# A change to a kernel

A Trainium2 kernel in raw Bass. Each change is traced through the code before it is run; then its result is given, and at the end why.

## The inputs

From the reference program:

~~~python
kernel_name = 'mk_audio_tower_d2_tok_aud1d512_r4_ba3caf'
~~~

The reference program's inputs, by name, type and shape:

~~~text
x: float32 [32, 80000]
L0_attn_fwd_Win: float32 [548, 128]
L0_attn_fwd_convw: float32 [288, 4]
L0_attn_fwd_convb: float32 [288]
L0_attn_fwd_dtbias: float32 [4]
L0_attn_fwd_Alog: float32 [4]
L0_attn_fwd_D: float32 [4]
L0_attn_fwd_normw: float32 [256]
L0_attn_fwd_Wout: float32 [128, 256]
L0_attn_bwd_Win: float32 [548, 128]
L0_attn_bwd_convw: float32 [288, 4]
L0_attn_bwd_convb: float32 [288]
L0_attn_bwd_dtbias: float32 [4]
L0_attn_bwd_Alog: float32 [4]
L0_attn_bwd_D: float32 [4]
L0_attn_bwd_normw: float32 [256]
L0_attn_bwd_Wout: float32 [128, 256]
L0_attn_proj_W: float32 [128, 256]
L0_attn_proj_b: float32 [128]
L0_attn_ln_g: float32 [128]
L0_attn_ln_b: float32 [128]
L0_ffn_gate_w: float32 [128, 8]
L0_ffn_gate_b: float32 [8]
L0_ffn_w1: float32 [8, 128, 512]
L0_ffn_b1: float32 [8, 512]
L0_ffn_w2: float32 [8, 512, 128]
L0_ffn_b2: float32 [8, 128]
L1_attn_Wq: float32 [128, 128]
L1_attn_Wk: float32 [128, 128]
L1_attn_bk: float32 [128]
L1_attn_Wv: float32 [128, 128]
L1_attn_pos: float32 [16, 8]
L1_ffn_input_patterns: float32 [512, 128]
L1_ffn_process_input_weights: float32 [256, 512]
L1_ffn_process_values: float32 [256, 64]
L1_ffn_output_input_weights: float32 [512, 64]
L1_ffn_output_patterns: float32 [512, 128]
~~~

## The kernel

This version passes the check below. Parts that the changes do not touch are left out, as marked.

~~~python
from contextlib import ExitStack
import numpy as np
import concourse.bass as bass
from concourse import mybir
ALU = mybir.AluOpType
ACT = mybir.ActivationFunctionType
F32 = mybir.dt.float32
U32 = mybir.dt.uint32
AX = mybir.AxisListType
P = 128
HOP = 128
L = 626
REAL = 625
TILES = 5
W = TILES * P
NS = 16
NH = 4
HD = 64
CH = 6
Q = 105
S = CH * Q
WIN = NS + Q
SC = Q + 1
PAD = 20
UW = PAD + W + 4
TAPS = 4
BC = 48
CW = 2 * P + BC
E = 8
BATCHES = E * TILES // 4
KB = 4
AW = 8
TAIL = AW - 1
NI, NP_, NO = 512, 256, 512
K1, K2, K3 = 64, 128, 64
EPS = 1e-5
GONE = -3.0e38
HQ = S // 2
HALF_UNITS = 20
LAYOUT = [
    ("ident", P), ("dct", P), ("scan_src", NH * SC), ("live", 1), ("mean256", 1), ("iota8", E),
    ("dtb", 2 * CH * NH), ("alog", 2 * CH * NH), ("wdt", 2 * NH), ("wz", 2 * 2 * P),
    ("convb", 6), ("dskip", 4), ("normw", 4), ("projb", P), ("lng", P), ("lnb", P),
    ("gate_w", E), ("gate_b", E), ("b1", E * KB), ("b2", P), ("tail", AW * TAIL), ("pos", AW), ("bk", 1),
# ... lines 45 to 48 left out
SETUP = [("wconv", 2 * CW), ("convw", 2 * TAPS * CW), ("wout", 4 * P), ("projT", 2 * P)]
AT, COLS, SETUP_COLS = {}, 0, 0
# ... lines 51 to 55 left out
    SETUP_COLS += _n
COUNTS = dict(
    x_in=32, xT_ps=1, xT_sb=1, h_ps=1, h_sb=1, var1=3, rstd1=3, u_done=1, uT_ps=1, u_sb=1,
    dt_ps=1, dt_arg=4, dt_act=3, proj_ps=HALF_UNITS, proj_sb=HALF_UNITS,
    dab_ps=12, scanned=12, mix_ps=12, m_done=12, xw_done=12, hs_sb=12, state_in=12, y_ps=12, y_tmp=12, y_gated=2, y_sq=2,
    o_ps=1, ub=1, r_norm=1, attn_scaled=2, h1_done=1,
    var2=3, rstd2=3, u2_done=1, u2T_ps=1, u2T_sb=1, gate_ps=1, gate_arg=1, gate_exp=1,
    gate_done=1, gT_ps=1, gT_sb=1, b2_ps=1, acc_done=BATCHES + 1, hid_ps=2 * E * KB, hid_sb=2 * E * KB, exp_ps=BATCHES,
    u3_done=1, u3T_ps=1, u3T_sb=1, qkv_ps=6, qkv_sb=6, lg_max=1, lg_done=1, lg_exp=1, den_tree=2, den_done=1, weighted=1, val_tree=4, att_done=1,
    attT_ps=1, h3_done=1, u4_done=1, u4T_ps=1, u4T_sb=1,
    h3_kept=1, a1_ps=5, a1_sb=5, sel1=5, s1T_ps=5, s1T_sb=5, a2_ps=5, a2_sb=5, top2=5, e2=5, sel2=5,
    wT_ps=5, wT_sb=5, agg_ps=5, agg_sb=5, a3_ps=5, a3_sb=5, sel3=5, oT_ps=5, oT_sb=5, fin_ps=5, out_sb=5, out_dma=32,
)
PE_ORDER = ("1333322332212222222222222122222223112232232222232222223222332222232222222322222223222222222112222223"
            "2332313113111312321222222311111111111311311113111111111111111311111311111311111111111111111111111131"
            "111111311112111113111113311311133332")
ACT_ORDER = ("1333322321222222222222222222222222222232222213222222232222222223222222222222222233112332212222222232"
             "2222222222222222222322222222222222222333332222222222222223333313113111331111123222222111111131311113"
             "1131111111111111112331131111311113131111332")
DVE_ORDER = ("2333223231333232333333123331211333233333233323333323333333233321233333333333323331111311111311112111"
             "311111311131111333311112111121111332111131111332333311333")
POOL_ORDER = ("231122112112211212122111111211113")
def merged(order, *stages):
    for digit in order:
        stage = stages[int(digit) - 1]
        if stage is not None:
            next(stage, None)
def last_expert(i):
    return (4 * i + 3) // TILES
class Signal:
    def __init__(self, sem, per):
        self.s, self.per = sem, per
    def __call__(self, b, k):
        return b * self.per + (k + 1)
def audio_tower(nc, NB, consts_d, setup_d, x_d, out_d):
    ctx = ExitStack()
    with ctx:
        def sb(name, shape, dt=F32):
            return ctx.enter_context(nc.sbuf_tensor(name, shape, dt))
        def ps(name, n):
            return ctx.enter_context(nc.psum_tensor(name, [P, n], F32))
        G = {n: Signal(ctx.enter_context(nc.semaphore(n)), c) for n, c in COUNTS.items()}
        weights_in = ctx.enter_context(nc.semaphore("weights_in"))
        setup_done = ctx.enter_context(nc.semaphore("setup_done"))
        fused_ps = ctx.enter_context(nc.semaphore("fused_ps"))
        link1, link2, link3 = (ctx.enter_context(nc.semaphore(f"link{i + 1}")) for i in range(3))
        alog_held = ctx.enter_context(nc.semaphore("alog_held"))
        a_exp = ctx.enter_context(nc.semaphore("a_exp"))
        pool_setup = ctx.enter_context(nc.semaphore("pool_setup"))
        cst = sb("cst", [P, COLS])
        hid = sb("hid", [P, 2, KB, W])
        def c(name, rows=P):
            at, n = AT[name]
            return cst[0:rows, at:at + n]
        def staged(name):
            at, n = AT[name]
            return hid[:].rearrange("p a j w -> p (a j w)")[:, at:at + n]
        ident = c("ident")
# ... lines 114 to 116 left out
        skip = sb("skip", [P, 4, P])
        zero1 = sb("zero1", [P, 1, 1])
# ... lines 119 to 122 left out
        h = sb("h", [P, TILES, P])
        stats = [sb(f"stats{i}", [P, TILES, 6]) for i in range(2)]
        mv = [sb(f"mv{i}", [P, TILES, 2]) for i in range(2)]
        vare = [sb(f"vare{i}", [P, 10]) for i in range(2)]
        rstd = [sb(f"rstd{i}", [P, 10]) for i in range(2)]
        u = sb("u", [P, TILES, P])
        xT = u[:].rearrange("p t d -> p (t d)")
        ub = sb("ub_t", [P, TILES, P])
        u_fm = sb("u_fm", [P, 2, UW])
        dtw = sb("dtw", [WIN, 5, 2 * CH * NH])
        dts = sb("dts", [WIN, 2 * CH, NH])
        dtA = sb("dtA", [WIN, 2 * CH * NH])
        dA = sb("dA", [WIN, 2 * CH, NH])
        xs4 = sb("xs", [P, 2, 2, NS + S])[:]
        zs4 = sb("zs", [P, 2, 2, W])[:]
        xs, zs, ysq = [xs4[:, d] for d in range(2)], [zs4[:, d, :, 0:S] for d in range(2)], [zs4[:, d] for d in range(2)]
        Bw = [sb(f"Bw{d}", [NS, CH, WIN]) for d in range(2)]
        Cs = [sb(f"Cs{d}", [NS, S]) for d in range(2)]
        Hs = [sb(f"Hs{d}", [NS, 2 * P]) for d in range(2)]
        Lt = [sb(f"Lt{d}", [WIN, NH, SC]) for d in range(2)]
        Mt = [sb(f"Mt{d}", [WIN, NH, Q]) for d in range(2)]
        Xw = [sb(f"Xw{d}", [WIN, NH, HD]) for d in range(2)]
        BL = [sb(f"BL{d}", [WIN, NH, NS]) for d in range(2)]
        yg = sb("yg", [P, 4, W])
        h2 = sb("h2", [P, TILES, P])
        un = sb("un", [P, TILES, P])
# ... lines 149 to 172 left out
        pS, pM, pD = ps("pS", 3 * 512), ps("pM", 3 * 512), ps("pD", 2 * 512)
        B0, B1, B2 = 0, 512, 1024
        def tok(t):
            return slice(t * P, (t + 1) * P)
        def tap(d, i, lo, n):
            at = PAD + lo + i - (TAPS - 1)
            return u_fm[:, d, at:at + n]
# ... lines 180 to 182 left out
        def weights_of(d, unit):
            if unit < 3:
                lo, n = ((2 * P, BC), (0, P), (P, P))[unit]
                return [(wconv[:, d, i, lo:lo + n], i) for i in range(TAPS)]
            z = c("wz").rearrange("p (d g n) -> p d g n", d=2, g=2)
            return [(z[:, d, unit - 3, :], TAPS - 1)]
        block = ctx.enter_context(nc.Block())
        @block.sync
        def _(sp):
# ... lines 192 to 198 left out
            def load(b):
                sp.wait_ge(G["xT_ps"].s, G["xT_ps"](b, 0))
                xb = x_d[bass.ds(b, 1), :, :]
                sp.dma_start(x_sb[:, 0:4, :], xb[:, 0:4 * P, :].rearrange("o (t p) d -> p (o t) d", p=P)).then_inc(G["x_in"].s, 16)
                sp.dma_start(x_sb[0:REAL - 4 * P, 4, :], xb[:, 4 * P:REAL, :].rearrange("o p d -> p (o d)")).then_inc(G["x_in"].s, 16)
            def store(b):
                sp.wait_ge(G["out_sb"].s, G["out_sb"](b, TILES))
                o = out_d[bass.ds(b, 1), :, :]
                sp.dma_start(o[:, 0:4 * P, :].rearrange("o (t p) d -> p (o t) d", p=P), hk[:, 0:4, :]).then_inc(G["out_dma"].s, 16)
                sp.dma_start(o[:, 4 * P:L, :].rearrange("o p d -> p (o d)"), hk[0:L - 4 * P, 4, :]).then_inc(G["out_dma"].s, 16)
            for b in range(3):
                load(b)
            with sp.Fori(3, NB) as b:
                load(b)
                store(b - 3)
            for b in range(NB - 3, NB):
                store(b)
            sp.wait_ge(G["out_dma"].s, NB * 32 + 1)
        def first(b):
            return isinstance(b, int) and b == 0
        def run(engine, order, stage1, stage2, stage3):
            merged(order, stage1(engine, 0), None, None)
            merged(order, stage1(engine, 1), stage2(engine, 0), None)
            with engine.Fori(2, NB) as b:
                merged(order, stage1(engine, b), stage2(engine, b - 1), stage3(engine, b - 2))
            merged(order, None, stage2(engine, NB - 1), stage3(engine, NB - 2))
            merged(order, None, None, stage3(engine, NB - 1))
        def normalized(pool, i, k, b, dst, src):
            var, rs = G[f"var{i + 1}"], G[f"rstd{i + 1}"]
            pool.wait_ge(var.s, var(b, k))
            nc.gpsimd.tensor_tensor(rstd[i][:, 0:TILES], vare[i][:, 0:TILES], mhalf[:, 0:TILES], ALU.pow).then_inc(rs.s, 1)
            pool.wait_ge(rs.s, rs(b, k))
            nc.gpsimd.tensor_tensor(tick_pool[:], zero1[:, 0, :], zero1[:, 0, :], ALU.add)
            for t in range(TILES):
                last = nc.gpsimd.tensor_scalar(dst[:, t, :], src[:, t, :], mv[i][:, t, 0:1], rstd[i][:, t:t + 1], ALU.subtract, ALU.mult)
            return last
        def pool_stage1(pool, b):
            normalized(pool, 0, 1, b, u, h).then_inc(G["u_done"].s, 1)
            yield
            pool.wait_ge(G["u_done"].s, G["u_done"](b, 1))
            pool.wait_ge(G["r_norm"].s, G["r_norm"](b, 0))
            nc.gpsimd.tensor_tensor(ub[:], u[:], c("projb").unsqueeze(1).broadcast_to((P, TILES, P)), ALU.add).then_inc(G["ub"].s, 1)
            for k in range(2 * CH):
                ch, d = divmod(k, 2)
                yield
                pool.wait_ge(G["xw_done"].s, G["xw_done"](b, k + 1))
                if ch:
                    pool.wait_ge(G["hs_sb"].s, G["hs_sb"](b, k - 1))
                zeros = zero1[0:NS, 0, :].broadcast_to((NS, 2 * P))
                src = Hs[d][:] if ch else zeros
                nc.gpsimd.tensor_tensor(Xw[d][0:NS].rearrange("p h e -> p (h e)"), src, zeros, ALU.add).then_inc(G["state_in"].s, 1)
            yield
            for d in range(2):
                if d:
                    yield
                else:
                    pool.wait_ge(G["o_ps"].s, G["o_ps"](b, 0))
                pool.wait_ge(G["y_tmp"].s, G["y_tmp"](b, 11 + d))
                pool.wait_ge(G["proj_sb"].s, G["proj_sb"](b, HALF_UNITS))
                dst = yg[:, 2 * d:2 * d + 2, 0:L] if d == 0 else yg[:, 2 * d:2 * d + 2, L - 1::-1]
                nc.gpsimd.tensor_tensor(dst, xs[d][:, :, 0:L], zs[d][:, :, 0:L], ALU.mult).then_inc(G["y_gated"].s, 1)
            yield
            pool.wait_ge(G["var1"].s, G["var1"](b, 2))
            nc.gpsimd.tensor_tensor(rstd[0][:], vare[0][:], mhalf[:], ALU.pow).then_inc(G["rstd1"].s, 1)
            yield
            normalized(pool, 0, 3, b, u, ub).then_inc(G["r_norm"].s, 1)
            pool.wait_ge(G["r_norm"].s, G["r_norm"](b, 1))
            nc.gpsimd.tensor_tensor(u[:], u[:], c("lng").unsqueeze(1).broadcast_to((P, TILES, P)), ALU.mult).then_inc(G["attn_scaled"].s, 1)
            yield
            pool.wait_ge(G["attn_scaled"].s, G["attn_scaled"](b, 1))
            nc.gpsimd.tensor_tensor(u[:], u[:], c("lnb").unsqueeze(1).broadcast_to((P, TILES, P)), ALU.add).then_inc(G["attn_scaled"].s, 1)
            yield
            pool.wait_ge(G["attn_scaled"].s, G["attn_scaled"](b, 2))
            nc.gpsimd.tensor_tensor(h[:], h[:], u[:], ALU.add).then_inc(G["h1_done"].s, 1)
# ... lines 273 to 302 left out
        def pool_stage3(pool, b):
            pool.wait_ge(G["h3_done"].s, G["h3_done"](b, 1))
            pool.wait_ge(G["out_dma"].s, G["out_dma"](b, 0))
            nc.gpsimd.tensor_tensor(hk[:], h2[:], zero1[:].broadcast_to((P, TILES, P)), ALU.add).then_inc(G["h3_kept"].s, 1)
            yield
        @block.gpsimd
        def _(pool):
            nc.gpsimd.memset(x_sb[:, 4, :], 0.0)
            nc.gpsimd.memset(u_fm[:], 0.0)
            nc.gpsimd.memset(zero1[:], 0.0)
            nc.gpsimd.memset(mhalf[:], -0.5)
            nc.gpsimd.memset(xs4[:, :, :, 0:NS], 0.0)
            nc.gpsimd.memset(yg[:, :, L:W], 0.0)
            nc.gpsimd.memset(q[:, W:], 0.0)
            nc.gpsimd.memset(v[:, W:], 0.0).then_inc(pool_setup, 1)
            run(pool, POOL_ORDER, pool_stage1, pool_stage2, pool_stage3)
        def pe_stage1(pe, b):
# ... lines 320 to 327 left out
                last = nc.tensor.matmul(pS[:, tok(t)], xT[:, tok(t)], c("dct"), start=True, stop=True)
# ... lines 329 to 342 left out
            for n in range(HALF_UNITS):
# ... lines 344 to 346 left out
                if n == 2:
                    pe.wait_ge(G["dt_arg"].s, G["dt_arg"](b, 1))
                if n >= 3:
                    pe.wait_ge(G["proj_sb"].s, G["proj_sb"](b, n - 2))
                blocks = weights_of(d, unit)
                rows = BC if unit == 0 else P
                for j, (wt, i) in enumerate(blocks):
                    last = nc.tensor.matmul(pS[0:rows, 512 * (n % 3):512 * (n % 3) + HQ], wt, tap(d, i, half * HQ, HQ),
                                            start=(j == 0), stop=(j == len(blocks) - 1))
                last.then_inc(G["proj_ps"].s, 1)
            def spread(k):
                ch, d = divmod(k, 2)
                yield
                if k:
                    pe.wait_ge(G["scanned"].s, G["scanned"](b, k))
                for hh in reversed(range(NH)):
                    last = nc.tensor.transpose(pS[0:WIN, hh * SC:hh * SC + WIN],
                                               dA[:, d * CH + ch, hh:hh + 1].broadcast_to((WIN, WIN)), ident[0:WIN, 0:WIN])
                last.then_inc(G["dab_ps"].s, 1)
                yield
                if k:
                    pe.wait_ge(G["m_done"].s, G["m_done"](b, k))
                nc.tensor.matmul(pS[0:WIN, B1:B1 + Q], Bw[d][:, ch, :], Cs[d][:, ch * Q:(ch + 1) * Q], start=True, stop=True)
                for g in range(2):
                    nc.tensor.transpose(pS[0:WIN, B1 + 112 + g * P:B1 + 112 + (g + 1) * P], xs[d][:, g, ch * Q:ch * Q + WIN], ident)
                nc.tensor.transpose(pS[0:WIN, B1 + 368:B1 + 368 + NS], Bw[d][:, ch, :], ident[0:NS, 0:NS]).then_inc(G["mix_ps"].s, 1)
            def combine(k):
                ch, d = divmod(k, 2)
                yield
                pe.wait_ge(G["m_done"].s, G["m_done"](b, k + 1))
                pe.wait_ge(G["state_in"].s, G["state_in"](b, k + 1))
                if k:
                    pe.wait_ge(G["y_tmp"].s, G["y_tmp"](b, k))
                    pe.wait_ge(G["hs_sb"].s, G["hs_sb"](b, k))
                for g in range(2):
                    y = pS[:, B2 + g * Q:B2 + (g + 1) * Q]
                    nc.tensor.matmul(y, skip[:, 2 * d + g, :], xs[d][:, g, NS + ch * Q:NS + (ch + 1) * Q], start=True, stop=False)
                    for r in range(2):
                        hh = 2 * g + r
                        nc.tensor.matmul(y[r * HD:(r + 1) * HD], Xw[d][:, hh, :], Mt[d][:, hh, :], start=False, stop=True)
                for hh in range(NH):
                    lo = B2 + 2 * Q + hh * HD
                    last = nc.tensor.matmul(pS[0:NS, lo:lo + HD], BL[d][:, hh, :], Xw[d][:, hh, :], start=True, stop=True)
                last.then_inc(G["y_ps"].s, 1)
            for k in range(2 * CH):
                yield
                if k == 0:
                    pe.wait_ge(G["proj_sb"].s, G["proj_sb"](b, HALF_UNITS))
                    pe.wait_ge(G["dt_arg"].s, G["dt_arg"](b, 4))
                yield from spread(k)
                yield
                yield from combine(k)
            yield
            pe.wait_ge(G["y_tmp"].s, G["y_tmp"](b, 12))
            pe.wait_ge(G["hs_sb"].s, G["hs_sb"](b, 12))
            for d in range(2):
                if d:
                    yield
                pe.wait_ge(G["y_gated"].s, G["y_gated"](b, d + 1))
                for t in range(TILES):
                    for g in range(2):
# ... lines 408 to 415 left out
                        last = nc.tensor.matmul(pS[:, at:at + 1], ysq[d][:, g, tok(t)], c("mean256"), start=(g == 0), stop=(g == 1))
# ... lines 417 to 564 left out
        def act_stage1(act, b):
# ... lines 566 to 588 left out
            for n in range(HALF_UNITS):
# ... lines 590 to 592 left out
                lo = half * HQ
                yield
                act.wait_ge(G["proj_ps"].s, G["proj_ps"](b, n + 1))
                if unit == 0:
                    nc.scalar.activation(Bw[d][:, half * CH // 2:(half + 1) * CH // 2, NS:WIN], px[0:NS].rearrange("p (c t) -> p c t", c=CH // 2),
                                         ACT.Silu, bias=cb[0:NS, d, 2:3])
                    last = nc.scalar.activation(Cs[d][:, lo:lo + HQ], px[32:32 + NS], ACT.Silu, bias=cb[32:32 + NS, d, 2:3])
                elif unit < 3:
                    last = nc.scalar.activation(xs[d][:, unit - 1, NS + lo:NS + lo + HQ], px, ACT.Silu, bias=cb[:, d, unit - 1:unit])
                else:
                    last = nc.scalar.activation(zs[d][:, unit - 3, lo:lo + HQ], px, ACT.Silu)
                last.then_inc(G["proj_sb"].s, 1)
            for k in range(2 * CH):
                yield
                ch, d = divmod(k, 2)
                act.wait_ge(G["y_ps"].s, G["y_ps"](b, k + 1))
                nc.scalar.copy(xs[d][:, :, ch * Q:(ch + 1) * Q], pS[:, B2:B2 + 2 * Q].rearrange("p (g t) -> p g t", g=2)).then_inc(G["y_tmp"].s, 1)
                act.wait_ge(G["state_in"].s, G["state_in"](b, k + 1))
                nc.scalar.copy(Hs[d][:], pS[0:NS, B2 + 2 * Q:B2 + 2 * Q + 2 * P]).then_inc(G["hs_sb"].s, 1)
            yield
            for d in range(2):
                yield
                act.wait_ge(G["y_gated"].s, G["y_gated"](b, d + 1))
                nc.scalar.square(ysq[d], yg[:, 2 * d:2 * d + 2]).then_inc(G["y_sq"].s, 1)
        def act_stage2(act, b):
            act.wait_ge(G["u2T_ps"].s, G["u2T_ps"](b, 1))
            nc.scalar.copy(uT[:], pM[:, 0:W]).then_inc(G["u2T_sb"].s, 1)
            yield
            act.preload_act_table_set("natural_log_exp_and_others")
# ... lines 622 to 687 left out
        def _(act):
# ... lines 689 to 691 left out
            nc.scalar.activation(nega[:], nega[:], ACT.Exp).then_inc(a_exp, 1)
            for d in range(2):
                for ch in range(CH):
                    last = nc.scalar.copy(Bw[d][:, ch, 0:NS], ident[0:NS, 0:NS])
            last.then_inc(a_exp, 1)
            run(act, ACT_ORDER, act_stage1, act_stage2, act_stage3)
        def linker(dve, sem):
            n = [0]
            def link(ins, lag=0):
                n[0] += 1
                ins.then_inc(sem, 1)
                if n[0] > lag:
                    dve.wait_ge(sem, n[0] - lag)
            return link
        def moments(link, i, src, var):
# ... lines 707 to 709 left out
            for t in range(TILES):
                last = nc.vector.bn_aggr(mv[i][:, t, :], stats[i][:, t, :])
            link(last)
            nc.vector.tensor_scalar(vare[i][:, 0:TILES], mv[i][:, :, 1], EPS, None, ALU.add).then_inc(var.s, 1)
        def dve_stage1(dve, b):
            link = linker(dve, link1)
            dve.wait_ge(G["h_sb"].s, G["h_sb"](b, 1))
            moments(link, 0, h, G["var1"])
            yield
            dve.wait_ge(G["dt_ps"].s, G["dt_ps"](b, 1))
            ND = 2 * CH * NH
            link(nc.vector.tensor_tensor(dtw[:, 0, :], pS[0:WIN, B2:B2 + ND], c("dtb", WIN), ALU.add))
            nc.vector.scalar_tensor_tensor(dtw[:, 1, :], dtw[:, 0, :], -1.0, dtw[:, 0, :], ALU.mult, ALU.max).then_inc(G["dt_arg"].s, 1)
            yield
            dve.wait_ge(G["dt_act"].s, G["dt_act"](b, 1))
            nc.vector.tensor_scalar(dtw[:, 2, :], dtw[:, 1, :], 1.0, None, ALU.add).then_inc(G["dt_arg"].s, 1)
            yield
            dve.wait_ge(G["dt_arg"].s, G["dt_arg"](b, 2))
            link(nc.vector.tensor_scalar(dtw[:, 4, :], dtw[:, 2, :], -1.0, None, ALU.add))
            link(nc.vector.tensor_tensor(dtw[:, 1, :], dtw[:, 1, :], dtw[:, 4, :], ALU.subtract))
            link(nc.vector.reciprocal(dtw[:, 4, :], dtw[:, 2, :]))
            link(nc.vector.tensor_tensor(dtw[:, 1, :], dtw[:, 1, :], dtw[:, 4, :], ALU.mult))
            yield
            dve.wait_ge(G["dt_act"].s, G["dt_act"](b, 2))
            link(nc.vector.tensor_tensor(dtw[:, 1, :], dtw[:, 1, :], dtw[:, 3, :], ALU.add))
            dflat = dts[:].rearrange("p c h -> p (c h)")
            link(nc.vector.scalar_tensor_tensor(dflat, dtw[:, 0, :], 0.0, dtw[:, 1, :], ALU.max, ALU.add))
            nc.vector.scalar_tensor_tensor(dtA[:], dflat, 2.0 ** -20, nega[0:WIN, :], ALU.mult, ALU.mult).then_inc(G["dt_arg"].s, 1)
            yield
            dve.wait_ge(G["dt_act"].s, G["dt_act"](b, 3))
            nc.vector.tensor_scalar(dA[:].rearrange("p c h -> p (c h)"), dtA[:], c("live", WIN), None, ALU.mult).then_inc(G["dt_arg"].s, 1)
            def scan(k):
                ch, d = divmod(k, 2)
                yield
                dve.wait_ge(G["dab_ps"].s, G["dab_ps"](b, k + 1))
                nc.vector.tensor_tensor_scan(Lt[d][:].rearrange("p h t -> p (h t)"), pS[0:WIN, NS - 1:NS - 1 + NH * SC],
                                             c("scan_src", WIN), 0.0, ALU.mult, ALU.add).then_inc(G["scanned"].s, 1)
                yield
                dve.wait_ge(G["mix_ps"].s, G["mix_ps"](b, k + 1))
                nc.vector.tensor_tensor(Xw[d][:], pS[0:WIN, B1 + 112:B1 + 368].rearrange("p (h e) -> p h e", h=NH),
                                        dts[:, d * CH + ch, :].unsqueeze(2).broadcast_to((WIN, NH, HD)), ALU.mult).then_inc(G["xw_done"].s, 1)
                yield
                dve.wait_ge(G["scanned"].s, G["scanned"](b, k + 1))
                nc.vector.tensor_tensor(BL[d][:], Lt[d][:, :, SC - 1:SC].broadcast_to((WIN, NH, NS)),
                                        pS[0:WIN, B1 + 368:B1 + 368 + NS].unsqueeze(1).broadcast_to((WIN, NH, NS)), ALU.mult)
                nc.vector.tensor_tensor(Mt[d][:], Lt[d][:, :, 1:SC],
                                        pS[0:WIN, B1:B1 + Q].unsqueeze(1).broadcast_to((WIN, NH, Q)), ALU.mult).then_inc(G["m_done"].s, 1)
            for k in range(2 * CH):
                yield
                yield from scan(k)
            yield
            dve.wait_ge(G["o_ps"].s, G["o_ps"](b, 1))
            nc.vector.tensor_scalar(vare[0][:], pS[:, 2 * W:2 * W + 10], EPS, None, ALU.add).then_inc(G["var1"].s, 1)
            yield
            dve.wait_ge(G["ub"].s, G["ub"](b, 1))
            dve.wait_ge(G["rstd1"].s, G["rstd1"](b, 2))
            for d in range(2):
                for t in range(TILES):
                    k = d * TILES + t
                    last = nc.vector.scalar_tensor_tensor(ub[:, t, :], pS[:, tok(k)], rstd[0][:, k:k + 1], ub[:, t, :], ALU.mult, ALU.add)
                link(last)
            moments(link, 0, ub, G["var1"])
            dve.sem_clear(link1)
# ... lines 773 to 797 left out
                link(nc.vector.tensor_tensor(lgt[:, 4 + j], c("iota8").unsqueeze(1).broadcast_to(wide),
                                             lgt[:, 3, :, j:j + 1].broadcast_to(wide), ALU.is_equal))
# ... lines 800 to 849 left out
            def places(spare):
                return [work[:, 0, :], work[:, 1, :], a2[:, spare:spare + 2, :].rearrange("p t n -> p (t n)")]
# ... lines 852 to 926 left out
def constants():
    k = np.arange(HOP)[:, None].astype(np.float64)
    t = np.arange(HOP)[None, :].astype(np.float64)
    D = np.cos(np.pi * (2.0 * t + 1.0) * k / (2.0 * HOP))
    scale = np.full((HOP, 1), np.sqrt(2.0 / HOP))
    scale[0, 0] = np.sqrt(1.0 / HOP)
    dct = (scale * D).astype(np.float32).T
    src = np.zeros((WIN, NH, SC), np.float32)
    src[:NS, :, 0] = 1.0
    for j in range(NS, WIN):
        src[j, :, j - NS + 1] = 1.0
    live = np.zeros((WIN, 1), np.float32)
    live[NS:] = 1.0
    tail = np.zeros((P, AW, TAIL), np.float32)
    for w in range(AW):
        tail[:, w, TAIL - w:] = GONE
    return dict(ident=np.eye(P, dtype=np.float32), dct=dct, scan_src=src, live=live, mean256=np.full((P, 1), 1 / 256, np.float32),
                iota8=np.tile(np.arange(E, dtype=np.float32), (P, 1)), tail=tail)
def laid_out(a):
    rows = lambda v: np.broadcast_to(np.asarray(v).reshape(1, -1), (P, v.size))
    o = {}
    dirs = ("fwd", "bwd")
    w = [a[f"L0_attn_{d}_Win"] for d in dirs]
    cw = [a[f"L0_attn_{d}_convw"] for d in dirs]
    cb = [a[f"L0_attn_{d}_convb"] for d in dirs]
    o["dtb"] = rows(np.concatenate([np.tile(a[f"L0_attn_{d}_dtbias"], CH) for d in dirs]))
    o["alog"] = rows(np.concatenate([np.tile(a[f"L0_attn_{d}_Alog"], CH) for d in dirs]))
    o["wdt"] = np.concatenate([x[544:548].T for x in w], 1)
    o["wz"] = np.concatenate([x[0:256].T for x in w], 1)
    def bc(x):
        gap = np.zeros(x.shape[:-1] + (NS,), x.dtype)
        return np.concatenate([x[..., 0:272], gap, x[..., 272:288]], -1)
    o["wconv"] = np.concatenate([bc(x[256:544].T) for x in w], 1)
    o["convw"] = rows(np.stack([bc(x.T) for x in cw]))
    cbl = np.zeros((P, 2, 3), np.float32)
    for d in range(2):
        cbl[:, d, 0], cbl[:, d, 1] = cb[d][0:128], cb[d][128:256]
        cbl[0:NS, d, 2], cbl[32:32 + NS, d, 2] = cb[d][256:272], cb[d][272:288]
    o["convb"] = cbl
    o["dskip"] = np.stack([np.repeat(a[f"L0_attn_{d}_D"], HD).reshape(2, P) for d in dirs]).reshape(4, P).T
    o["normw"] = np.stack([a[f"L0_attn_{d}_normw"].reshape(2, P) for d in dirs]).reshape(4, P).T
    o["wout"] = np.concatenate([a[f"L0_attn_{d}_Wout"] for d in dirs], 1)
    pw = a["L0_attn_proj_W"]
    o["projT"] = np.concatenate([pw[:, 0:P].T, pw[:, P:].T], 1)
    o["projb"], o["lng"], o["lnb"] = rows(a["L0_attn_proj_b"]), rows(a["L0_attn_ln_g"]), rows(a["L0_attn_ln_b"])
    o["gate_w"], o["gate_b"] = a["L0_ffn_gate_w"], rows(a["L0_ffn_gate_b"])
    o["b1"] = a["L0_ffn_b1"].reshape(E * KB, P).T
    o["b2"] = a["L0_ffn_b2"]
    o["w1"] = a["L0_ffn_w1"].transpose(1, 0, 2)
    o["w2"] = a["L0_ffn_w2"].reshape(E, KB, P, P).transpose(2, 0, 1, 3)
    o["pos"] = np.tile(a["L1_attn_pos"], (8, 1))
    o["bk"] = a["L1_attn_bk"].reshape(P, 1)
    o["wq"], o["wk"], o["wv"] = a["L1_attn_Wq"], a["L1_attn_Wk"], a["L1_attn_Wv"]
    o["ipT"] = a["L1_ffn_input_patterns"].T
    o["pwT"] = a["L1_ffn_process_input_weights"].T.reshape(4, P, NP_).transpose(1, 0, 2)
    o["pv"] = a["L1_ffn_process_values"].reshape(2, P, HD).transpose(1, 0, 2)
    o["owT"] = a["L1_ffn_output_input_weights"].T
    o["op"] = a["L1_ffn_output_patterns"].reshape(4, P, P).transpose(1, 0, 2)
    return o
def packed(parts, layout, cols):
    out = np.zeros((P, cols), np.float32)
    for name, n in layout:
        at = AT[name][0]
        v = parts[name]
        v = v.reshape(v.shape[0], -1)
        out[0:v.shape[0], at:at + n] = v
    return out
def kernel(**inputs):
    from concourse import bacc
    from concourse.bass_utils import run_bass_kernel_spmd
    a = {k: np.asarray(v) for k, v in inputs.items()}
    NB = a["x"].shape[0]
    nc = bacc.Bacc("TRN2", target_bir_lowering=False, num_devices=1)
    parts = {**constants(), **laid_out(a)}
    consts, setup = packed(parts, LAYOUT, COLS), packed(parts, SETUP, SETUP_COLS)
    x = np.ascontiguousarray(a["x"]).reshape(NB, REAL, HOP)
    cd = nc.dram_tensor("in_weights", consts.shape, F32, kind="ExternalInput").ap()
    sd = nc.dram_tensor("in_setup", setup.shape, F32, kind="ExternalInput").ap()
    xd = nc.dram_tensor("in_x", x.shape, F32, kind="ExternalInput").ap()
    od = nc.dram_tensor("out", (NB, L, P), F32, kind="ExternalOutput").ap()
    audio_tower(nc, NB, cd, sd, xd, od)
    r = run_bass_kernel_spmd(nc, [{"in_weights": consts, "in_setup": setup, "in_x": x}], core_ids=[0])
    return r.results[0]["out"]
~~~

## The check

Each version is built for the chip and then run in the instruction-level simulator with its race detector on. The run must end, and the outputs must be finite and agree with the reference within bounds. A version can fail by a data race, a semaphore race, a deadlock, NaN or inf, wrong values, a read of memory that it has not written, or a refusal by the build. The simulator fills memory that was never written with NaN and refuses most reads of bytes that still belong to an earlier tile. The race detector takes semaphore waits and drains, with what follows from them, as order. Queue order serves between TensorE's matmuls and transposes, except in the row-tile case below; on another engine it does not order a compute instruction's write after an earlier compute instruction's read, whatever the distance. It also counts as data races, when nothing orders them, two engines on one PSUM bank and 32-partition quadrant, reads included; two matmuls from different row tiles of one tiling mode into one bank and quadrant; and two Pool instructions in which different Q7 cores both read or both write the same 16 partitions, the cores being counted from each operand's start partition. A wait on an engine's compute instruction covers its earlier compute instructions. Most reads of SBUF or PSUM bytes last written under another tensor's name are refused, padding included.

## Change 1, to the kernel above

~~~diff
--- before.py
+++ after.py
@@ -21,6 +21,8 @@
 S = CH * Q
 WIN = NS + Q
 SC = Q + 1
+SE = SC + NS
+RING = 4
 PAD = 20
 UW = PAD + W + 4
 TAPS = 4
@@ -37,8 +39,10 @@
 GONE = -3.0e38
 HQ = S // 2
 HALF_UNITS = 20
+DA_UNIT = 8
+DA_AT = 352
 LAYOUT = [
-    ("ident", P), ("dct", P), ("scan_src", NH * SC), ("live", 1), ("mean256", 1), ("iota8", E),
+    ("ident", P), ("dct", P), ("scan_src", NH * SE), ("live", 2), ("mean256", 1), ("iota8", E),
     ("dtb", 2 * CH * NH), ("alog", 2 * CH * NH), ("wdt", 2 * NH), ("wz", 2 * 2 * P),
     ("convb", 6), ("dskip", 4), ("normw", 4), ("projb", P), ("lng", P), ("lnb", P),
     ("gate_w", E), ("gate_b", E), ("b1", E * KB), ("b2", P), ("tail", AW * TAIL), ("pos", AW), ("bk", 1),
@@ -56,8 +60,8 @@
     SETUP_COLS += _n
 COUNTS = dict(
     x_in=32, xT_ps=1, xT_sb=1, h_ps=1, h_sb=1, var1=3, rstd1=3, u_done=1, uT_ps=1, u_sb=1,
-    dt_ps=1, dt_arg=4, dt_act=3, proj_ps=HALF_UNITS, proj_sb=HALF_UNITS,
-    dab_ps=12, scanned=12, mix_ps=12, m_done=12, xw_done=12, hs_sb=12, state_in=12, y_ps=12, y_tmp=12, y_gated=2, y_sq=2,
+    dt_ps=1, dt_arg=3, dt_act=3, dA_ps=1, dA_sb=1, dA_out=16, ab0=48, ab1=48, ab2=48, ab3=48, proj_ps=HALF_UNITS, proj_sb=HALF_UNITS,
+    scanned=12, mix_ps=12, m_done=12, y_ps=12, y_tmp=12, y_gated=2, pad_zero=1, y_sq=2,
     o_ps=1, ub=1, r_norm=1, attn_scaled=2, h1_done=1,
     var2=3, rstd2=3, u2_done=1, u2T_ps=1, u2T_sb=1, gate_ps=1, gate_arg=1, gate_exp=1,
     gate_done=1, gT_ps=1, gT_sb=1, b2_ps=1, acc_done=BATCHES + 1, hid_ps=2 * E * KB, hid_sb=2 * E * KB, exp_ps=BATCHES,
@@ -66,15 +70,15 @@
     h3_kept=1, a1_ps=5, a1_sb=5, sel1=5, s1T_ps=5, s1T_sb=5, a2_ps=5, a2_sb=5, top2=5, e2=5, sel2=5,
     wT_ps=5, wT_sb=5, agg_ps=5, agg_sb=5, a3_ps=5, a3_sb=5, sel3=5, oT_ps=5, oT_sb=5, fin_ps=5, out_sb=5, out_dma=32,
 )
-PE_ORDER = ("1333322332212222222222222122222223112232232222232222223222332222232222222322222223222222222112222223"
-            "2332313113111312321222222311111111111311311113111111111111111311111311111311111111111111111111111131"
-            "111111311112111113111113311311133332")
-ACT_ORDER = ("1333322321222222222222222222222222222232222213222222232222222223222222222222222233112332212222222232"
-             "2222222222222222222322222222222222222333332222222222222223333313113111331111123222222111111131311113"
-             "1131111111111111112331131111311113131111332")
-DVE_ORDER = ("2333223231333232333333123331211333233333233323333323333333233321233333333333323331111311111311112111"
-             "311111311131111333311112111121111332111131111332333311333")
-POOL_ORDER = ("231122112112211212122111111211113")
+PE_ORDER = ("13333322321222222222222323223223222232322222222322222222233232222222222222222223222222222222222323233333"
+            "31232322222213111333111111111111111111111111111111111111131111111111111111111111111111111113111111111111"
+            "11311331311233233")
+ACT_ORDER = ("33331222222232322122222222222222322322232222232223222232222222222222222222222322222222233333332222222222"
+             "22222222222222222222222222222222233322222222222222223333333313232222223331311111111211111111111111111111"
+             "11111111111111111111311111311131332")
+DVE_ORDER = ("23332323323333332333323333323332333233333323333333323333233333233123233333321311133333323132311111111111"
+             "1211111113111133333331221333")
+POOL_ORDER = ("332112222222221112111")
 def merged(order, *stages):
     for digit in order:
         stage = stages[int(digit) - 1]
@@ -87,7 +91,7 @@
         self.s, self.per = sem, per
     def __call__(self, b, k):
         return b * self.per + (k + 1)
-def audio_tower(nc, NB, consts_d, setup_d, x_d, out_d):
+def audio_tower(nc, NB, consts_d, setup_d, x_d, out_d, rows_d):
     ctx = ExitStack()
     with ctx:
         def sb(name, shape, dt=F32):
@@ -123,6 +127,7 @@
         h = sb("h", [P, TILES, P])
         stats = [sb(f"stats{i}", [P, TILES, 6]) for i in range(2)]
         mv = [sb(f"mv{i}", [P, TILES, 2]) for i in range(2)]
+        nmean = [sb(f"nmean{i}", [P, TILES]) for i in range(2)]
         vare = [sb(f"vare{i}", [P, 10]) for i in range(2)]
         rstd = [sb(f"rstd{i}", [P, 10]) for i in range(2)]
         u = sb("u", [P, TILES, P])
@@ -131,18 +136,19 @@
         u_fm = sb("u_fm", [P, 2, UW])
         dtw = sb("dtw", [WIN, 5, 2 * CH * NH])
         dts = sb("dts", [WIN, 2 * CH, NH])
-        dtA = sb("dtA", [WIN, 2 * CH * NH])
-        dA = sb("dA", [WIN, 2 * CH, NH])
-        xs4 = sb("xs", [P, 2, 2, NS + S])[:]
+        dtA_wide = sb("dtA", [WIN, P])
+        dtA = dtA_wide[:, 0:2 * CH * NH]
+        dAT = sb("dAT", [2 * CH * NH, SE])
+        ab = [sb(f"ab{i}", [WIN, NH, SE]) for i in range(RING)]
+        xs_all = sb("xs", [P, 2, 2, CH + 1, WIN])
+        xs4 = xs_all[:].rearrange("p d g c t -> p d g (c t)")
+        states = xs_all[:].rearrange("p d g c t -> p (d g) c t")[:, :, :, 0:NS]
         zs4 = sb("zs", [P, 2, 2, W])[:]
         xs, zs, ysq = [xs4[:, d] for d in range(2)], [zs4[:, d, :, 0:S] for d in range(2)], [zs4[:, d] for d in range(2)]
         Bw = [sb(f"Bw{d}", [NS, CH, WIN]) for d in range(2)]
-        Cs = [sb(f"Cs{d}", [NS, S]) for d in range(2)]
-        Hs = [sb(f"Hs{d}", [NS, 2 * P]) for d in range(2)]
-        Lt = [sb(f"Lt{d}", [WIN, NH, SC]) for d in range(2)]
-        Mt = [sb(f"Mt{d}", [WIN, NH, Q]) for d in range(2)]
+        Cs = [sb(f"Cs{d}", [NS, CH, WIN]) for d in range(2)]
+        Mt = [sb(f"Mt{d}", [WIN, NH, WIN]) for d in range(2)]
         Xw = [sb(f"Xw{d}", [WIN, NH, HD]) for d in range(2)]
-        BL = [sb(f"BL{d}", [WIN, NH, NS]) for d in range(2)]
         yg = sb("yg", [P, 4, W])
         h2 = sb("h2", [P, TILES, P])
         un = sb("un", [P, TILES, P])
@@ -206,11 +212,24 @@
                 o = out_d[bass.ds(b, 1), :, :]
                 sp.dma_start(o[:, 0:4 * P, :].rearrange("o (t p) d -> p (o t) d", p=P), hk[:, 0:4, :]).then_inc(G["out_dma"].s, 16)
                 sp.dma_start(o[:, 4 * P:L, :].rearrange("o p d -> p (o d)"), hk[0:L - 4 * P, 4, :]).then_inc(G["out_dma"].s, 16)
+            def spread_decays(b):
+                sp.wait_ge(G["dA_sb"].s, G["dA_sb"](b, 1))
+                sp.wait_ge(G["scanned"].s, G["scanned"](b, 0))
+                sp.dma_start(rows_d.rearrange("k (h t) -> (k h) t", h=NH), dAT[:]).then_inc(G["dA_out"].s, 16)
+                sp.wait_ge(G["dA_out"].s, G["dA_out"](b, 16))
+                for k in range(2 * CH):
+                    ch, d = divmod(k, 2)
+                    at = d * CH + ch
+                    sp.wait_ge(G["m_done"].s, G["m_done"](b, max(k + 1 - RING, 0)))
+                    sp.dma_start(ab[k % RING][:].rearrange("p h t -> p (h t)"),
+                                 rows_d[at:at + 1, :].broadcast_to((WIN, NH * SE))).then_inc(G[f"ab{k % RING}"].s, 16)
             for b in range(3):
                 load(b)
+                spread_decays(b)
             with sp.Fori(3, NB) as b:
                 load(b)
                 store(b - 3)
+                spread_decays(b)
             for b in range(NB - 3, NB):
                 store(b)
             sp.wait_ge(G["out_dma"].s, NB * 32 + 1)
@@ -230,7 +249,7 @@
             pool.wait_ge(rs.s, rs(b, k))
             nc.gpsimd.tensor_tensor(tick_pool[:], zero1[:, 0, :], zero1[:, 0, :], ALU.add)
             for t in range(TILES):
-                last = nc.gpsimd.tensor_scalar(dst[:, t, :], src[:, t, :], mv[i][:, t, 0:1], rstd[i][:, t:t + 1], ALU.subtract, ALU.mult)
+                last = nc.gpsimd.tensor_scalar(dst[:, t, :], src[:, t, :], nmean[i][:, t:t + 1], rstd[i][:, t:t + 1], ALU.add, ALU.mult)
             return last
         def pool_stage1(pool, b):
             normalized(pool, 0, 1, b, u, h).then_inc(G["u_done"].s, 1)
@@ -238,15 +257,6 @@
             pool.wait_ge(G["u_done"].s, G["u_done"](b, 1))
             pool.wait_ge(G["r_norm"].s, G["r_norm"](b, 0))
             nc.gpsimd.tensor_tensor(ub[:], u[:], c("projb").unsqueeze(1).broadcast_to((P, TILES, P)), ALU.add).then_inc(G["ub"].s, 1)
-            for k in range(2 * CH):
-                ch, d = divmod(k, 2)
-                yield
-                pool.wait_ge(G["xw_done"].s, G["xw_done"](b, k + 1))
-                if ch:
-                    pool.wait_ge(G["hs_sb"].s, G["hs_sb"](b, k - 1))
-                zeros = zero1[0:NS, 0, :].broadcast_to((NS, 2 * P))
-                src = Hs[d][:] if ch else zeros
-                nc.gpsimd.tensor_tensor(Xw[d][0:NS].rearrange("p h e -> p (h e)"), src, zeros, ALU.add).then_inc(G["state_in"].s, 1)
             yield
             for d in range(2):
                 if d:
@@ -255,8 +265,14 @@
                     pool.wait_ge(G["o_ps"].s, G["o_ps"](b, 0))
                 pool.wait_ge(G["y_tmp"].s, G["y_tmp"](b, 11 + d))
                 pool.wait_ge(G["proj_sb"].s, G["proj_sb"](b, HALF_UNITS))
-                dst = yg[:, 2 * d:2 * d + 2, 0:L] if d == 0 else yg[:, 2 * d:2 * d + 2, L - 1::-1]
-                nc.gpsimd.tensor_tensor(dst, xs[d][:, :, 0:L], zs[d][:, :, 0:L], ALU.mult).then_inc(G["y_gated"].s, 1)
+                for g in range(2):
+                    for c0, c1, n in ((0, CH - 1, Q), (CH - 1, CH, L - (CH - 1) * Q)):
+                        dst = yg[:, 2 * d + g, :] if d == 0 else yg[:, 2 * d + g, L - 1::-1]
+                        last = nc.gpsimd.tensor_tensor(dst[:, c0 * Q:c0 * Q + (c1 - c0) * n].rearrange("p (c t) -> p c t", t=n),
+                                                       xs_all[:, d, g, c0:c1, NS:NS + n],
+                                                       zs[d][:, g, c0 * Q:c0 * Q + (c1 - c0) * n].rearrange("p (c t) -> p c t", t=n), ALU.mult)
+                last.then_inc(G["y_gated"].s, 1)
+            nc.gpsimd.memset(states, 0.0).then_inc(G["pad_zero"].s, 1)
             yield
             pool.wait_ge(G["var1"].s, G["var1"](b, 2))
             nc.gpsimd.tensor_tensor(rstd[0][:], vare[0][:], mhalf[:], ALU.pow).then_inc(G["rstd1"].s, 1)
@@ -311,7 +327,10 @@
             nc.gpsimd.memset(u_fm[:], 0.0)
             nc.gpsimd.memset(zero1[:], 0.0)
             nc.gpsimd.memset(mhalf[:], -0.5)
-            nc.gpsimd.memset(xs4[:, :, :, 0:NS], 0.0)
+            nc.gpsimd.memset(dtA_wide[:], 0.0)
+            nc.gpsimd.memset(dAT[:, 0:1], 0.0)
+            nc.gpsimd.memset(dAT[:, SC:SE], 1.0)
+            nc.gpsimd.memset(states, 0.0)
             nc.gpsimd.memset(yg[:, :, L:W], 0.0)
             nc.gpsimd.memset(q[:, W:], 0.0)
             nc.gpsimd.memset(v[:, W:], 0.0).then_inc(pool_setup, 1)
@@ -348,57 +367,55 @@
                     pe.wait_ge(G["dt_arg"].s, G["dt_arg"](b, 1))
                 if n >= 3:
                     pe.wait_ge(G["proj_sb"].s, G["proj_sb"](b, n - 2))
+                if n == DA_UNIT:
+                    pe.wait_ge(G["dt_act"].s, G["dt_act"](b, 3))
+                    at = 512 * (n % 3) + DA_AT
+                    nc.tensor.transpose(pS[:, at:at + WIN], dtA_wide[:], ident[0:WIN, 0:WIN]).then_inc(G["dA_ps"].s, 1)
                 blocks = weights_of(d, unit)
                 rows = BC if unit == 0 else P
                 for j, (wt, i) in enumerate(blocks):
                     last = nc.tensor.matmul(pS[0:rows, 512 * (n % 3):512 * (n % 3) + HQ], wt, tap(d, i, half * HQ, HQ),
                                             start=(j == 0), stop=(j == len(blocks) - 1))
                 last.then_inc(G["proj_ps"].s, 1)
-            def spread(k):
+            def mix(k):
                 ch, d = divmod(k, 2)
-                yield
-                if k:
-                    pe.wait_ge(G["scanned"].s, G["scanned"](b, k))
-                for hh in reversed(range(NH)):
-                    last = nc.tensor.transpose(pS[0:WIN, hh * SC:hh * SC + WIN],
-                                               dA[:, d * CH + ch, hh:hh + 1].broadcast_to((WIN, WIN)), ident[0:WIN, 0:WIN])
-                last.then_inc(G["dab_ps"].s, 1)
-                yield
-                if k:
-                    pe.wait_ge(G["m_done"].s, G["m_done"](b, k))
-                nc.tensor.matmul(pS[0:WIN, B1:B1 + Q], Bw[d][:, ch, :], Cs[d][:, ch * Q:(ch + 1) * Q], start=True, stop=True)
+                at = B1 * (k % 2)
+                yield
+                if k >= 2:
+                    pe.wait_ge(G["m_done"].s, G["m_done"](b, k - 1))
+                nc.tensor.matmul(pS[0:WIN, at:at + WIN], Bw[d][:, ch, :], Cs[d][:, ch, :], start=True, stop=True)
+                yield
+                if k >= 2:
+                    pe.wait_ge(G["y_tmp"].s, G["y_tmp"](b, k - 1))
+                elif k == 0:
+                    pe.wait_ge(G["pad_zero"].s, G["pad_zero"](b, 0))
                 for g in range(2):
-                    nc.tensor.transpose(pS[0:WIN, B1 + 112 + g * P:B1 + 112 + (g + 1) * P], xs[d][:, g, ch * Q:ch * Q + WIN], ident)
-                nc.tensor.transpose(pS[0:WIN, B1 + 368:B1 + 368 + NS], Bw[d][:, ch, :], ident[0:NS, 0:NS]).then_inc(G["mix_ps"].s, 1)
+                    last = nc.tensor.transpose(pS[0:WIN, at + P + g * P:at + P + (g + 1) * P], xs[d][:, g, ch * WIN:(ch + 1) * WIN], ident)
+                last.then_inc(G["mix_ps"].s, 1)
             def combine(k):
                 ch, d = divmod(k, 2)
                 yield
-                pe.wait_ge(G["m_done"].s, G["m_done"](b, k + 1))
-                pe.wait_ge(G["state_in"].s, G["state_in"](b, k + 1))
                 if k:
                     pe.wait_ge(G["y_tmp"].s, G["y_tmp"](b, k))
-                    pe.wait_ge(G["hs_sb"].s, G["hs_sb"](b, k))
                 for g in range(2):
-                    y = pS[:, B2 + g * Q:B2 + (g + 1) * Q]
-                    nc.tensor.matmul(y, skip[:, 2 * d + g, :], xs[d][:, g, NS + ch * Q:NS + (ch + 1) * Q], start=True, stop=False)
-                    for r in range(2):
-                        hh = 2 * g + r
-                        nc.tensor.matmul(y[r * HD:(r + 1) * HD], Xw[d][:, hh, :], Mt[d][:, hh, :], start=False, stop=True)
+                    nc.tensor.matmul(pS[:, B2 + g * WIN:B2 + (g + 1) * WIN], skip[:, 2 * d + g, :], xs[d][:, g, NS + ch * WIN:NS + (ch + 1) * WIN],
+                                     start=(g == 0), stop=False)
+                yield
+                pe.wait_ge(G["m_done"].s, G["m_done"](b, k + 1))
                 for hh in range(NH):
-                    lo = B2 + 2 * Q + hh * HD
-                    last = nc.tensor.matmul(pS[0:NS, lo:lo + HD], BL[d][:, hh, :], Xw[d][:, hh, :], start=True, stop=True)
+                    g, r = divmod(hh, 2)
+                    last = nc.tensor.matmul(pS[r * HD:(r + 1) * HD, B2 + g * WIN:B2 + (g + 1) * WIN], Xw[d][:, hh, :], Mt[d][:, hh, :],
+                                            start=False, stop=(g == 1))
                 last.then_inc(G["y_ps"].s, 1)
+            yield
+            pe.wait_ge(G["proj_sb"].s, G["proj_sb"](b, HALF_UNITS))
+            yield from mix(0)
             for k in range(2 * CH):
-                yield
-                if k == 0:
-                    pe.wait_ge(G["proj_sb"].s, G["proj_sb"](b, HALF_UNITS))
-                    pe.wait_ge(G["dt_arg"].s, G["dt_arg"](b, 4))
-                yield from spread(k)
-                yield
+                if k + 1 < 2 * CH:
+                    yield from mix(k + 1)
                 yield from combine(k)
             yield
             pe.wait_ge(G["y_tmp"].s, G["y_tmp"](b, 12))
-            pe.wait_ge(G["hs_sb"].s, G["hs_sb"](b, 12))
             for d in range(2):
                 if d:
                     yield
@@ -593,12 +610,17 @@
                 lo = half * HQ
                 yield
                 act.wait_ge(G["proj_ps"].s, G["proj_ps"](b, n + 1))
+                if n == DA_UNIT:
+                    at = 512 * (n % 3) + DA_AT
+                    nc.scalar.copy(dAT[:, 1:SC], pS[0:2 * CH * NH, at + NS:at + WIN]).then_inc(G["dA_sb"].s, 1)
                 if unit == 0:
                     nc.scalar.activation(Bw[d][:, half * CH // 2:(half + 1) * CH // 2, NS:WIN], px[0:NS].rearrange("p (c t) -> p c t", c=CH // 2),
                                          ACT.Silu, bias=cb[0:NS, d, 2:3])
-                    last = nc.scalar.activation(Cs[d][:, lo:lo + HQ], px[32:32 + NS], ACT.Silu, bias=cb[32:32 + NS, d, 2:3])
+                    last = nc.scalar.activation(Cs[d][:, half * CH // 2:(half + 1) * CH // 2, 0:Q], px[32:32 + NS].rearrange("p (c t) -> p c t", c=CH // 2),
+                                                ACT.Silu, bias=cb[32:32 + NS, d, 2:3])
                 elif unit < 3:
-                    last = nc.scalar.activation(xs[d][:, unit - 1, NS + lo:NS + lo + HQ], px, ACT.Silu, bias=cb[:, d, unit - 1:unit])
+                    last = nc.scalar.activation(xs_all[:, d, unit - 1, half * CH // 2:(half + 1) * CH // 2, NS:WIN], px.rearrange("p (c t) -> p c t", c=CH // 2),
+                                                ACT.Silu, bias=cb[:, d, unit - 1:unit])
                 else:
                     last = nc.scalar.activation(zs[d][:, unit - 3, lo:lo + HQ], px, ACT.Silu)
                 last.then_inc(G["proj_sb"].s, 1)
@@ -606,9 +628,7 @@
                 yield
                 ch, d = divmod(k, 2)
                 act.wait_ge(G["y_ps"].s, G["y_ps"](b, k + 1))
-                nc.scalar.copy(xs[d][:, :, ch * Q:(ch + 1) * Q], pS[:, B2:B2 + 2 * Q].rearrange("p (g t) -> p g t", g=2)).then_inc(G["y_tmp"].s, 1)
-                act.wait_ge(G["state_in"].s, G["state_in"](b, k + 1))
-                nc.scalar.copy(Hs[d][:], pS[0:NS, B2 + 2 * Q:B2 + 2 * Q + 2 * P]).then_inc(G["hs_sb"].s, 1)
+                nc.scalar.copy(xs[d][:, :, NS + ch * WIN:NS + (ch + 1) * WIN], pS[:, B2:B2 + 2 * WIN].rearrange("p (g t) -> p g t", g=2)).then_inc(G["y_tmp"].s, 1)
             yield
             for d in range(2):
                 yield
@@ -692,7 +712,8 @@
             nc.scalar.activation(nega[:], nega[:], ACT.Exp).then_inc(a_exp, 1)
             for d in range(2):
                 for ch in range(CH):
-                    last = nc.scalar.copy(Bw[d][:, ch, 0:NS], ident[0:NS, 0:NS])
+                    nc.scalar.copy(Bw[d][:, ch, 0:NS], ident[0:NS, 0:NS])
+                    last = nc.scalar.copy(Cs[d][:, ch, Q:WIN], ident[0:NS, 0:NS])
             last.then_inc(a_exp, 1)
             run(act, ACT_ORDER, act_stage1, act_stage2, act_stage3)
         def linker(dve, sem):
@@ -710,6 +731,7 @@
             for t in range(TILES):
                 last = nc.vector.bn_aggr(mv[i][:, t, :], stats[i][:, t, :])
             link(last)
+            nc.vector.tensor_scalar(nmean[i][:], mv[i][:, :, 0], -1.0, None, ALU.mult)
             nc.vector.tensor_scalar(vare[i][:, 0:TILES], mv[i][:, :, 1], EPS, None, ALU.add).then_inc(var.s, 1)
         def dve_stage1(dve, b):
             link = linker(dve, link1)
@@ -735,28 +757,28 @@
             dflat = dts[:].rearrange("p c h -> p (c h)")
             link(nc.vector.scalar_tensor_tensor(dflat, dtw[:, 0, :], 0.0, dtw[:, 1, :], ALU.max, ALU.add))
             nc.vector.scalar_tensor_tensor(dtA[:], dflat, 2.0 ** -20, nega[0:WIN, :], ALU.mult, ALU.mult).then_inc(G["dt_arg"].s, 1)
-            yield
-            dve.wait_ge(G["dt_act"].s, G["dt_act"](b, 3))
-            nc.vector.tensor_scalar(dA[:].rearrange("p c h -> p (c h)"), dtA[:], c("live", WIN), None, ALU.mult).then_inc(G["dt_arg"].s, 1)
+            link(nc.vector.tensor_scalar(dflat, dflat, c("live", WIN)[:, 0:1], c("live", WIN)[:, 1:2], ALU.mult, ALU.add))
             def scan(k):
+                yield
+                arrived = G[f"ab{k % RING}"]
+                dve.wait_ge(arrived.s, arrived(b, 16 * (k // RING + 1)))
+                decays = ab[k % RING][:].rearrange("p h t -> p (h t)")
+                nc.vector.tensor_tensor_scan(decays, decays, c("scan_src", WIN), 0.0, ALU.mult, ALU.add).then_inc(G["scanned"].s, 1)
+            def weigh(k):
                 ch, d = divmod(k, 2)
-                yield
-                dve.wait_ge(G["dab_ps"].s, G["dab_ps"](b, k + 1))
-                nc.vector.tensor_tensor_scan(Lt[d][:].rearrange("p h t -> p (h t)"), pS[0:WIN, NS - 1:NS - 1 + NH * SC],
-                                             c("scan_src", WIN), 0.0, ALU.mult, ALU.add).then_inc(G["scanned"].s, 1)
+                at = B1 * (k % 2)
                 yield
                 dve.wait_ge(G["mix_ps"].s, G["mix_ps"](b, k + 1))
-                nc.vector.tensor_tensor(Xw[d][:], pS[0:WIN, B1 + 112:B1 + 368].rearrange("p (h e) -> p h e", h=NH),
-                                        dts[:, d * CH + ch, :].unsqueeze(2).broadcast_to((WIN, NH, HD)), ALU.mult).then_inc(G["xw_done"].s, 1)
-                yield
+                nc.vector.tensor_tensor(Xw[d][:], pS[0:WIN, at + P:at + 3 * P].rearrange("p (h e) -> p h e", h=NH),
+                                        dts[:, d * CH + ch, :].unsqueeze(2).broadcast_to((WIN, NH, HD)), ALU.mult)
                 dve.wait_ge(G["scanned"].s, G["scanned"](b, k + 1))
-                nc.vector.tensor_tensor(BL[d][:], Lt[d][:, :, SC - 1:SC].broadcast_to((WIN, NH, NS)),
-                                        pS[0:WIN, B1 + 368:B1 + 368 + NS].unsqueeze(1).broadcast_to((WIN, NH, NS)), ALU.mult)
-                nc.vector.tensor_tensor(Mt[d][:], Lt[d][:, :, 1:SC],
-                                        pS[0:WIN, B1:B1 + Q].unsqueeze(1).broadcast_to((WIN, NH, Q)), ALU.mult).then_inc(G["m_done"].s, 1)
+                nc.vector.tensor_tensor(Mt[d][:], ab[k % RING][:, :, 1:SE],
+                                        pS[0:WIN, at:at + WIN].unsqueeze(1).broadcast_to((WIN, NH, WIN)), ALU.mult).then_inc(G["m_done"].s, 1)
+            yield from scan(0)
             for k in range(2 * CH):
-                yield
-                yield from scan(k)
+                if k + 1 < 2 * CH:
+                    yield from scan(k + 1)
+                yield from weigh(k)
             yield
             dve.wait_ge(G["o_ps"].s, G["o_ps"](b, 1))
             nc.vector.tensor_scalar(vare[0][:], pS[:, 2 * W:2 * W + 10], EPS, None, ALU.add).then_inc(G["var1"].s, 1)
@@ -931,12 +953,12 @@
     scale = np.full((HOP, 1), np.sqrt(2.0 / HOP))
     scale[0, 0] = np.sqrt(1.0 / HOP)
     dct = (scale * D).astype(np.float32).T
-    src = np.zeros((WIN, NH, SC), np.float32)
+    src = np.zeros((WIN, NH, SE), np.float32)
     src[:NS, :, 0] = 1.0
     for j in range(NS, WIN):
         src[j, :, j - NS + 1] = 1.0
-    live = np.zeros((WIN, 1), np.float32)
-    live[NS:] = 1.0
+    live = np.zeros((WIN, 2), np.float32)
+    live[NS:, 0], live[:NS, 1] = 1.0, 1.0
     tail = np.zeros((P, AW, TAIL), np.float32)
     for w in range(AW):
         tail[:, w, TAIL - w:] = GONE
@@ -996,7 +1018,7 @@
     from concourse.bass_utils import run_bass_kernel_spmd
     a = {k: np.asarray(v) for k, v in inputs.items()}
     NB = a["x"].shape[0]
-    nc = bacc.Bacc("TRN2", target_bir_lowering=False, num_devices=1)
+    nc = bacc.Bacc("TRN2", target_bir_lowering=False, num_devices=1, dynamic_dma_scratch_size=8192)
     parts = {**constants(), **laid_out(a)}
     consts, setup = packed(parts, LAYOUT, COLS), packed(parts, SETUP, SETUP_COLS)
     x = np.ascontiguousarray(a["x"]).reshape(NB, REAL, HOP)
@@ -1004,6 +1026,7 @@
     sd = nc.dram_tensor("in_setup", setup.shape, F32, kind="ExternalInput").ap()
     xd = nc.dram_tensor("in_x", x.shape, F32, kind="ExternalInput").ap()
     od = nc.dram_tensor("out", (NB, L, P), F32, kind="ExternalOutput").ap()
-    audio_tower(nc, NB, cd, sd, xd, od)
+    rd = nc.dram_tensor("decay_rows", (2 * CH, NH * SE), F32, kind="Internal").ap()
+    audio_tower(nc, NB, cd, sd, xd, od, rd)
     r = run_bass_kernel_spmd(nc, [{"in_weights": consts, "in_setup": setup, "in_x": x}], core_ids=[0])
     return r.results[0]["out"]
~~~

### Trace

1. The diff, hunk by hunk.
   - Constants: SE=122, RING=4, DA_UNIT=8, DA_AT=352; scan_src widens, live becomes two columns.
   - COUNTS: dt_arg goes 4 to 3; dA_ps, dA_sb, dA_out, ab0..3 and pad_zero are new; dab_ps, xw_done, hs_sb and state_in are gone. The order strings change.
   - Buffers: nmean, dtA_wide, dAT, ab[4], xs_all [P,2,2,7,121] with states, Cs and Mt widened; dA, Hs, Lt, BL removed.
   - SP: spread_decays, through DRAM decay_rows.
   - Pool: nmean in normalized, state copies removed, gating split in pieces, states cleared, setup memsets.
   - PE: dtA transpose at n=8 into pS bank 2; mix/combine on banks 0/1 and 2.
   - ACT: dAT copy, re-blocked Cs/xs, one y copy.
   - DVE: nmean, in-place dflat masking, scan/weigh.
   - Host: tables, scratch size 8192, internal DRAM tensor.

2. Counting convention. `b * self.per + (k + 1)` with the final `NB * 32 + 1` means that the semaphores start at 1, so G(b,n) stands for n increments within item b. The starting increments are in left-out lines.

3. Ring of four. DMA k waits `G["m_done"](b, max(k + 1 - RING, 0))`. For k=0..3 that is all of item b-1; k=4 needs one weigh (unit 0, same slot); k=11 needs eight (units 0..7, unit 7 uses slot 3). Each slot gets three DMAs, 48 increments, and the scan waits 16, 32, 48. Can two DMAs on one slot semaphore overlap? DMA k+4 starts after m_done of k, which follows the scan's wait on the full count, so no.

4. decay_rows and dAT reuse. The store to rows_d waits `G["scanned"](b, 0)`: every earlier scan saw its read DMA land. The broadcast reads wait for dA_out, as the Trainium skill's DMA page requires of a read after a DMA write. The next ACT write of dAT follows y_ps of the previous item, which follows m_done, scanned, ab and dA_out. Bytes of dAT: column 0 and 106..121 from Pool memsets, 1..105 from ACT, so all 122 are written. The lines that wait on pool_setup are left out.

5. PSUM at n=8. Bank 2, columns 1376..1496; the projection uses 1024..1338, so no overlap. The wait on proj_sb(6) covers unit 5, the bank's earlier reader. The later start=True clears bits, not data. ACT reads after proj_ps(9), and unit 11 waits proj_sb(9), whose increment follows the dAT copy. The transpose reads 128 columns: 48 from DVE/ACT, 80 from Pool's memset. PE's wait on dt_act(3) needs ACT to issue that before unit 8; those lines are left out.

6. mix/combine. Unit k uses bank k%2, columns 0..120 and 128..383, within 512. It waits m_done(k-1), thus units 0..k-2; unit k-2 is the last reader of that bank. The transpose of xs waits y_tmp(k-1), so unit k-2's state is there. In bank 2 the g=0 skip matmul alone clears the bits; g=1 uses disjoint columns, finds clear bits and overwrites, and the head matmuls add. The skip product reads the next block's states as zero, so columns 105..120 become the new state. Index limit: 16+6*121=742, within 847.

7. Xw and Mt reuse. Unit k writes Xw[d] after mix_ps(k+1), and PE issued that after y_tmp of unit k-2, hence after combine(k-2). Mt follows the same wait. Units 0 and 1 follow the previous item through proj_sb and the stage chain.

8. states memset. Pool clears it after y_tmp(12), and PE's k=0 transpose waits pad_zero(b,0). Its bytes (0..15 of each block) are disjoint from the gate's reads (16 onward), so no Pool write follows a read there. The pieces cover 0..524 and 525..625.

9. nmean. link(last) waits for bn_aggr; nmean and vare write different buffers, and var's increment on the later one covers nmean. Reuse is ordered like that of mv.

10. Orders. Pool stage 1 has 8 segments and eight ones. DVE stage 1 shows 5 + 24 + 2 = 31, and the string holds 17 + 14 = 31 ones. PE and ACT cannot be fully counted, with lines left out.

11. Removed waits. dt_arg(4) had one printed waiter, removed with it. hs_sb, state_in, xw_done and dab_ps have no printed waiter left.

12. Space. Growth is about ab 7808, xs 3216, dAT 488, Mt 512, Cs 768, dtA 320, tables 260, nmean 40; removed are Lt 3392, Hs 2048, BL 512, dA 192. Net is near 7.3 KB, against 8192 freed from scratch if that argument takes it from SBUF. The total cannot be formed.

13. dflat on DVE. The sequence is now `link(... dflat ...)`, then `nc.vector.scalar_tensor_tensor(dtA[:], dflat, 2.0 ** -20, nega[0:WIN, :], ...).then_inc(G["dt_arg"].s, 1)`, then at once `link(nc.vector.tensor_scalar(dflat, dflat, live0, live1, ...))`. The first link waits for dflat's write. The dtA instruction then reads all 48 columns of dts on 121 partitions, and the next DVE instruction overwrites exactly those bytes. Is there a wait on dt_arg(3) between? The instruction increments only dt_arg, and DVE waits on no dt_arg value after it. The yield with its dt_act(3) wait, which used to follow, was removed. link waits after its own instruction, not before. So nothing orders this write after that read; by the check, queue order on DVE does not serve for a write after a read. The old code had no such pair: dts was never rewritten within an item.

14. Could a transitive order cover it? The wait just before the dtA instruction is on link1, from an earlier instruction. The pair is adjacent on one engine, so no cross-engine path fits in between. It occurs in every item, on every schedule.

15. Weighing. Values look right: live gives rows 0..15 a factor of 1, and the scan restarts at column 0. The ring, banks and DRAM round trip are ordered. The unordered overwrite of dts comes early in item 0, ahead of any scan. The forecast is a data race on dts between two neighbouring DVE instructions, with unseen lines on dt_act placement as a lesser risk.

Verdict before the run: it fails with a data race (chance of passing: 10 in 100).

### Result

The version passed the check. It also gave the right result on a Trainium2 chip.

## Why change 1 passed

A near version failed with a data race:

~~~text
RaceCondition: Single-core race (core 0)
READ(dts) without proper synchronization with prior op WRITE(dts) which is DVE instruction #35, but this READ is only synchronized with DVE instructions through #34.
Prior Instruction I-4794 : DVE TensorScalarPtr out=[dt.float32@dts_set:[[48, 121], [1, 48]]] in=[dt.float32@dts_set:[[48, 121], [1, 48]], dt.float32@cst_set+744:[[13274, 121], [1, 1]], dt.float32@cst_set+745:[[13274, 121], [1, 1]]] op0=AluOpType.mult reverse0=False op1=AluOpType.add reverse1=False apply_transpose=False is_tensor_scalar_addr=False is_scalar_tensor_tensor=False is_tensor_tensor_scan=False negate_second_output=False 
[cut]
~~~

From that version to this one (the hunks that bear on the fault; 8 others are left out):

~~~diff
--- before.py
+++ after.py
@@ -746,5 +758,5 @@
             link(nc.vector.scalar_tensor_tensor(dflat, dtw[:, 0, :], 0.0, dtw[:, 1, :], ALU.max, ALU.add))
             nc.vector.scalar_tensor_tensor(dtA[:], dflat, 2.0 ** -20, nega[0:WIN, :], ALU.mult, ALU.mult).then_inc(G["dt_arg"].s, 1)
-            nc.vector.tensor_scalar(dflat, dflat, c("live", WIN)[:, 0:1], c("live", WIN)[:, 1:2], ALU.mult, ALU.add)
+            link(nc.vector.tensor_scalar(dflat, dflat, c("live", WIN)[:, 0:1], c("live", WIN)[:, 1:2], ALU.mult, ALU.add))
             def scan(k):
                 yield
~~~

The easiest place to break was the in-place rewrite of `dts`. `weigh(0)` waits only for `mix_ps` before `Xw` multiplies by `dts[:, d * CH + ch, :]`. PE's increment does not depend on the `live` masking. The `scanned` wait, which would cover the masking because the scan comes later on DVE, stands after that multiply. What orders the read is the new line `link(nc.vector.tensor_scalar(dflat, dflat, ...))`: it increments `link1` and DVE waits for it at once.

The near version had the same instruction bare. Its message names it as the prior write, DVE #35, with a read of `dts` synchronized only through #34. The reader is cut off; likely it is the first `Xw` multiply, and #34 likely the `dtA` instruction, reached through `dt_arg`, the transpose, `dAT` and the `ab0` wait. The rule comes from the message. The Trainium skill's VectorE page says that the pipeline drain does not make a same-engine read after write safe, but it also measured that one intervening VectorE instruction removes the stale read. Here `scan(0)` and `scan(1)` stand between the two, so the failure is shown for the detector, not for the chip.

The opposite pair, the `dtA` instruction reading `dflat` before the masking overwrites it, stands in both versions. Neither run reports it. No printed line waits between the two, and the material does not show why the detector accepts it, although the check's stated rule would count it. The chip run gave the right result; that is one run, not proof of order.

The trace in hindsight. Steps 13 and 14 led to the wrong forecast. Step 13 read the code rightly: "link waits after its own instruction, not before", and no wait separates the `dtA` read from the overwrite. The check's text supports calling that a race, yet this version passed, so "on every schedule" was too certain. The step assumed that the detector would report a pair in which the overwriting instruction itself reads the same bytes; that assumption had no test, and why it is not reported remains unshown.

The trace never followed the masked `dts` to its reader. No step asked what orders `dts[:, d * CH + ch, :]` in `weigh(0)` after the masking. Step 7 covers only the reuse of `Xw` and `Mt`. The printed code showed that `mix_ps` does not carry the order, that `scanned` is awaited too late for `Xw`, and that `link` closes it. Recounted, the ring waits, PSUM columns, DVE and Pool segment counts and the 7268-byte growth hold.

To carry over. When a change rewrites a buffer in place on VectorE, find its first later reader and check that a wait covering the rewrite stands before that read, not merely before a later instruction, as the `scanned` wait does.
